# Reordering the tensor engine's turn in the relational layer: per-relation output products delayed into the following turn, with row picks, turn-backs and loop peeling rearranged around them

A Trainium2 kernel in raw Bass, reviewed for correctness before it was run.

## The reference

~~~python
import numpy as np
import jax
import jax.numpy as jnp
def _softmax(x, axis=-1):
    return jax.nn.softmax(x, axis=axis)
def _gelu(x):
    return jax.nn.gelu(x, approximate=True)
def _silu(x):
    return jax.nn.silu(x)
def _sigmoid(x):
    return jax.nn.sigmoid(x)
def _layernorm(x, axis=-1, eps=1e-05):
    m = jnp.mean(x, axis=axis, keepdims=True)
    v = jnp.var(x, axis=axis, keepdims=True)
    return (x - m) / jnp.sqrt(v + eps)
def _scatter_add(tgt, idx, src, axis=0):
    return tgt.at[idx].add(src)
def _segment_sum(src, seg, n):
    return jax.ops.segment_sum(src, seg, n)
kernel_name = 'mk_gnn_preln_d4_gnn_r32_aec227'
def setup_inputs(seed: int=0):
    np.random.seed(seed)
    _w = jnp.asarray
    def _rec_inputs():
        import jax
        import jax.numpy as jnp
        _gk = jax.random.key(seed)
        x = -0.000202 + 1 * jax.random.normal(jax.random.fold_in(_gk, 1), (3125, 64), jnp.float32)
        _s = jax.random.randint(jax.random.fold_in(_gk, 2), (50000,), 0, 3125, jnp.int32)
        _d = jax.random.randint(jax.random.fold_in(_gk, 3), (50000,), 0, 3125, jnp.int32)
        _loop = jnp.arange(3125, dtype=jnp.int32)
        src = jnp.concatenate([_s, _d, _loop])
        dst = jnp.concatenate([_d, _s, _loop])
        _o = jnp.argsort(dst, stable=True)
        src = src[_o]
        dst = dst[_o]
        edge_attr_8 = 0.000254156 + 0.999948 * jax.random.normal(jax.random.fold_in(_gk, 12), (103125, 8), jnp.float32)
        edge_type_16 = jax.random.randint(jax.random.fold_in(_gk, 14), (103125,), 0, 16, jnp.int32)
        return (x, src, dst, edge_attr_8, edge_type_16)
    x, src, dst, edge_attr_8, edge_type_16 = _rec_inputs()
    def _L0_gnn_setup():
        import jax, jax.numpy as jnp
        import numpy as np
        N = 3125
        E = 50000
        DIN = 64
        DOUT = 64
        EPS = 1e-12
        def _sage_conv(x, src, dst, Wl, bl, Wr):
            agg = jax.ops.segment_sum(x[src], dst, num_segments=N)
            return agg @ Wl.T + bl + x @ Wr.T
        key = jax.random.key(seed)
        ks = jax.random.split(key, 10)
        x = jax.random.normal(ks[0], (N, DIN), dtype=jnp.float32)
        edge_index = jax.random.randint(ks[1], (2, E), 0, N, dtype=jnp.int32)
        edge_feature = jax.random.normal(ks[2], (E, 8), dtype=jnp.float32)
        s_in = 1.0 / np.sqrt(DIN)
        s_out = 1.0 / np.sqrt(DOUT)
        W1l = jax.random.uniform(ks[3], (DOUT, DIN), jnp.float32, -s_in, s_in)
        b1l = jax.random.uniform(ks[4], (DOUT,), jnp.float32, -s_in, s_in)
        W1r = jax.random.uniform(ks[5], (DOUT, DIN), jnp.float32, -s_in, s_in)
        W2l = jax.random.uniform(ks[6], (DOUT, DOUT), jnp.float32, -s_out, s_out)
        b2l = jax.random.uniform(ks[7], (DOUT,), jnp.float32, -s_out, s_out)
        W2r = jax.random.uniform(ks[8], (DOUT, DOUT), jnp.float32, -s_out, s_out)
        return {'x': x, 'edge_index': edge_index, 'edge_feature': edge_feature, 'W1l': W1l, 'b1l': b1l, 'W1r': W1r, 'W2l': W2l, 'b2l': b2l, 'W2r': W2r}
    _L0_gnn_all = _L0_gnn_setup()
    _L0_gnn_in = {k: v for k, v in _L0_gnn_all.items() if k in ('W1l', 'b1l', 'W1r', 'W2l', 'b2l', 'W2r')}
    del _L0_gnn_all
    def _L1_gnn_setup():
        import jax, jax.numpy as jnp
        import numpy as np
        N_NODES = 50000
        N_EDGES = 25000
        D_IN = 64
        D_OUT = 64
        NUM_RELS = 16
        key = jax.random.key(seed)
        k1, k2, k3, k4, k5 = jax.random.split(key, 5)
        feat = jax.random.normal(k1, (N_NODES, D_IN), dtype=jnp.float32)
        weight = jax.random.normal(k2, (NUM_RELS, D_IN, D_OUT), dtype=jnp.float32) * 0.05
        src = jax.random.randint(k3, (N_EDGES,), 0, N_NODES, dtype=jnp.int32)
        dst = jax.random.randint(k4, (N_EDGES,), 0, N_NODES, dtype=jnp.int32)
        etypes = jax.random.randint(k5, (N_EDGES,), 0, NUM_RELS, dtype=jnp.int32)
        return {'feat': feat, 'weight': weight, 'src': src, 'dst': dst, 'etypes': etypes}
    _L1_gnn_all = _L1_gnn_setup()
    _L1_gnn_in = {k: v for k, v in _L1_gnn_all.items() if k in ('weight',)}
    del _L1_gnn_all
    def _L2_gnn_setup():
        import jax, jax.numpy as jnp
        import numpy as np
        N_NODES = 50000
        N_EDGES = 25000
        D = 64
        NEG_SLOPE = 0.2
        def _gat_conv(x, src, dst, W, a_src, a_dst, b, n_nodes):
            h = x @ W
            alpha_s = h @ a_src
            alpha_d = h @ a_dst
            e = alpha_s[src] + alpha_d[dst]
            e = jnp.where(e > 0, e, NEG_SLOPE * e)
            m = jax.ops.segment_max(e, dst, num_segments=n_nodes)
            m = jnp.where(jnp.isfinite(m), m, 0.0)
            ex = jnp.exp(e - m[dst])
            s = jax.ops.segment_sum(ex, dst, num_segments=n_nodes)
            alpha = ex / (s[dst] + 1e-16)
            out = jax.ops.segment_sum(alpha[:, None] * h[src], dst, num_segments=n_nodes)
            return out + b
        def _add_self_loops(edge_index, n_nodes):
            loop = jnp.arange(n_nodes, dtype=edge_index.dtype)
            src = jnp.concatenate([edge_index[0], loop])
            dst = jnp.concatenate([edge_index[1], loop])
            return (src, dst)
        key = jax.random.key(seed)
        ks = jax.random.split(key, 16)
        x = jax.random.normal(ks[0], (N_NODES, D), dtype=jnp.float32)
        edge_index = jax.random.randint(ks[1], (2, N_EDGES), 0, N_NODES, dtype=jnp.int32)
        sc = 1.0 / np.sqrt(D)
        def lin(k):
            return jax.random.uniform(k, (D, D), jnp.float32, -sc, sc)
        def att(k):
            return jax.random.uniform(k, (D,), jnp.float32, -sc, sc)
        return {'x': x, 'edge_index': edge_index, 'W1': lin(ks[2]), 'a1s': att(ks[3]), 'a1d': att(ks[4]), 'b1': jnp.zeros((D,), jnp.float32), 'W2': lin(ks[5]), 'a2s': att(ks[6]), 'a2d': att(ks[7]), 'b2': jnp.zeros((D,), jnp.float32), 'W3': lin(ks[8]), 'a3s': att(ks[9]), 'a3d': att(ks[10]), 'b3': jnp.zeros((D,), jnp.float32)}
    _L2_gnn_all = _L2_gnn_setup()
    _L2_gnn_in = {k: v for k, v in _L2_gnn_all.items() if k in ('W1', 'a1s', 'a1d', 'b1', 'W2', 'a2s', 'a2d', 'b2', 'W3', 'a3s', 'a3d', 'b3')}
    del _L2_gnn_all
    def _L3_gnn_setup():
        import jax, jax.numpy as jnp
        import numpy as np
        N_NODES = 3125
        IN_DIM = 64
        HID = 64
        N_EDGES = 50000
        EPS = 1e-05
        SLOPE = 0.01
        def _glorot(key, shape):
            fan_in, fan_out = (shape[1], shape[0])
            lim = jnp.sqrt(6.0 / (fan_in + fan_out))
            return jax.random.uniform(key, shape, jnp.float32, -lim, lim)
        def _sage_mean(h, src, dst, W_self, W_neigh, b):
            msg_sum = jax.ops.segment_sum(h[src], dst, num_segments=N_NODES)
            deg = jax.ops.segment_sum(jnp.ones_like(dst, jnp.float32), dst, num_segments=N_NODES)
            h_neigh = msg_sum / jnp.maximum(deg, 1.0)[:, None]
            return h @ W_self.T + h_neigh @ W_neigh.T + b
        def _bn(h, gamma, beta):
            mu = jnp.mean(h, axis=0)
            var = jnp.mean(jnp.square(h - mu), axis=0)
            return (h - mu) * jax.lax.rsqrt(var + EPS) * gamma + beta
        key = jax.random.key(seed)
        ks = jax.random.split(key, 8)
        x = jax.random.normal(ks[0], (N_NODES, IN_DIM), jnp.float32)
        src = jax.random.randint(ks[1], (N_EDGES,), 0, N_NODES, jnp.int32)
        dst = jax.random.randint(ks[2], (N_EDGES,), 0, N_NODES, jnp.int32)
        edge_index = jnp.stack([src, dst])
        return {'x': x, 'edge_index': edge_index, 'W_self1': _glorot(ks[3], (HID, IN_DIM)), 'W_neigh1': _glorot(ks[4], (HID, IN_DIM)), 'b1': jnp.zeros((HID,), jnp.float32), 'gamma1': jnp.ones((HID,), jnp.float32), 'beta1': jnp.zeros((HID,), jnp.float32), 'W_self2': _glorot(ks[5], (HID, HID)), 'W_neigh2': _glorot(ks[6], (HID, HID)), 'b2': jnp.zeros((HID,), jnp.float32), 'gamma2': jnp.ones((HID,), jnp.float32), 'beta2': jnp.zeros((HID,), jnp.float32)}
    _L3_gnn_all = _L3_gnn_setup()
    _L3_gnn_in = {k: v for k, v in _L3_gnn_all.items() if k in ('W_self1', 'W_neigh1', 'b1', 'gamma1', 'beta1', 'W_self2', 'W_neigh2', 'b2', 'gamma2', 'beta2')}
    del _L3_gnn_all
    return {'x': x, 'src': src, 'dst': dst, 'edge_attr_8': edge_attr_8, 'edge_type_16': edge_type_16, 'L0_gnn_W1l': _L0_gnn_in['W1l'], 'L0_gnn_b1l': _L0_gnn_in['b1l'], 'L0_gnn_W1r': _L0_gnn_in['W1r'], 'L0_gnn_W2l': _L0_gnn_in['W2l'], 'L0_gnn_b2l': _L0_gnn_in['b2l'], 'L0_gnn_W2r': _L0_gnn_in['W2r'], 'L1_gnn_weight': _L1_gnn_in['weight'], 'L2_gnn_W1': _L2_gnn_in['W1'], 'L2_gnn_a1s': _L2_gnn_in['a1s'], 'L2_gnn_a1d': _L2_gnn_in['a1d'], 'L2_gnn_b1': _L2_gnn_in['b1'], 'L2_gnn_W2': _L2_gnn_in['W2'], 'L2_gnn_a2s': _L2_gnn_in['a2s'], 'L2_gnn_a2d': _L2_gnn_in['a2d'], 'L2_gnn_b2': _L2_gnn_in['b2'], 'L2_gnn_W3': _L2_gnn_in['W3'], 'L2_gnn_a3s': _L2_gnn_in['a3s'], 'L2_gnn_a3d': _L2_gnn_in['a3d'], 'L2_gnn_b3': _L2_gnn_in['b3'], 'L3_gnn_W_self1': _L3_gnn_in['W_self1'], 'L3_gnn_W_neigh1': _L3_gnn_in['W_neigh1'], 'L3_gnn_b1': _L3_gnn_in['b1'], 'L3_gnn_gamma1': _L3_gnn_in['gamma1'], 'L3_gnn_beta1': _L3_gnn_in['beta1'], 'L3_gnn_W_self2': _L3_gnn_in['W_self2'], 'L3_gnn_W_neigh2': _L3_gnn_in['W_neigh2'], 'L3_gnn_b2': _L3_gnn_in['b2'], 'L3_gnn_gamma2': _L3_gnn_in['gamma2'], 'L3_gnn_beta2': _L3_gnn_in['beta2']}
def reference(x, src, dst, edge_attr_8, edge_type_16, L0_gnn_W1l, L0_gnn_b1l, L0_gnn_W1r, L0_gnn_W2l, L0_gnn_b2l, L0_gnn_W2r, L1_gnn_weight, L2_gnn_W1, L2_gnn_a1s, L2_gnn_a1d, L2_gnn_b1, L2_gnn_W2, L2_gnn_a2s, L2_gnn_a2d, L2_gnn_b2, L2_gnn_W3, L2_gnn_a3s, L2_gnn_a3d, L2_gnn_b3, L3_gnn_W_self1, L3_gnn_W_neigh1, L3_gnn_b1, L3_gnn_gamma1, L3_gnn_beta1, L3_gnn_W_self2, L3_gnn_W_neigh2, L3_gnn_b2, L3_gnn_gamma2, L3_gnn_beta2):
    import jax
    import jax.numpy as jnp
    def _L0_gnn_ref(x, edge_index, edge_feature, W1l, b1l, W1r, W2l, b2l, W2r):
        import jax, jax.numpy as jnp
        import numpy as np
        N = 3125
        E = 50000
        DIN = 64
        DOUT = 64
        EPS = 1e-12
        def _sage_conv(x, src, dst, Wl, bl, Wr):
            agg = jax.ops.segment_sum(x[src], dst, num_segments=N)
            return agg @ Wl.T + bl + x @ Wr.T
        src, dst = (edge_index[0], edge_index[1])
        h = _sage_conv(x, src, dst, W1l, b1l, W1r)
        h = jax.nn.relu(h)
        nrm = jnp.linalg.norm(h, axis=-1, keepdims=True)
        h = h / jnp.maximum(nrm, EPS)
        out = _sage_conv(h, src, dst, W2l, b2l, W2r)
        return out
    def _L1_gnn_ref(feat, weight, src, dst, etypes):
        import jax, jax.numpy as jnp
        import numpy as np
        N_NODES = 50000
        N_EDGES = 25000
        D_IN = 64
        D_OUT = 64
        NUM_RELS = 16
        num_rels = weight.shape[0]
        h_src = feat[src]
        msg = jnp.zeros((h_src.shape[0], weight.shape[2]), dtype=feat.dtype)
        for r in range(num_rels):
            mask = etypes == r
            msg = msg + h_src * mask[:, None].astype(feat.dtype) @ weight[r]
        out = jax.ops.segment_sum(msg, dst, num_segments=feat.shape[0])
        return out
    def _L2_gnn_ref(x, edge_index, W1, a1s, a1d, b1, W2, a2s, a2d, b2, W3, a3s, a3d, b3):
        import jax, jax.numpy as jnp
        import numpy as np
        N_NODES = 50000
        N_EDGES = 25000
        D = 64
        NEG_SLOPE = 0.2
        def _gat_conv(x, src, dst, W, a_src, a_dst, b, n_nodes):
            h = x @ W
            alpha_s = h @ a_src
            alpha_d = h @ a_dst
            e = alpha_s[src] + alpha_d[dst]
            e = jnp.where(e > 0, e, NEG_SLOPE * e)
            m = jax.ops.segment_max(e, dst, num_segments=n_nodes)
            m = jnp.where(jnp.isfinite(m), m, 0.0)
            ex = jnp.exp(e - m[dst])
            s = jax.ops.segment_sum(ex, dst, num_segments=n_nodes)
            alpha = ex / (s[dst] + 1e-16)
            out = jax.ops.segment_sum(alpha[:, None] * h[src], dst, num_segments=n_nodes)
            return out + b
        def _add_self_loops(edge_index, n_nodes):
            loop = jnp.arange(n_nodes, dtype=edge_index.dtype)
            src = jnp.concatenate([edge_index[0], loop])
            dst = jnp.concatenate([edge_index[1], loop])
            return (src, dst)
        n = x.shape[0]
        src, dst = _add_self_loops(edge_index, n)
        h = _gat_conv(x, src, dst, W1, a1s, a1d, b1, n)
        h = jax.nn.relu(h)
        h = _gat_conv(h, src, dst, W2, a2s, a2d, b2, n)
        h = jax.nn.relu(h)
        return _gat_conv(h, src, dst, W3, a3s, a3d, b3, n)
    def _L3_gnn_ref(x, edge_index, W_self1, W_neigh1, b1, gamma1, beta1, W_self2, W_neigh2, b2, gamma2, beta2):
        import jax, jax.numpy as jnp
        import numpy as np
        N_NODES = 3125
        IN_DIM = 64
        HID = 64
        N_EDGES = 50000
        EPS = 1e-05
        SLOPE = 0.01
        def _glorot(key, shape):
            fan_in, fan_out = (shape[1], shape[0])
            lim = jnp.sqrt(6.0 / (fan_in + fan_out))
            return jax.random.uniform(key, shape, jnp.float32, -lim, lim)
        def _sage_mean(h, src, dst, W_self, W_neigh, b):
            msg_sum = jax.ops.segment_sum(h[src], dst, num_segments=N_NODES)
            deg = jax.ops.segment_sum(jnp.ones_like(dst, jnp.float32), dst, num_segments=N_NODES)
            h_neigh = msg_sum / jnp.maximum(deg, 1.0)[:, None]
            return h @ W_self.T + h_neigh @ W_neigh.T + b
        def _bn(h, gamma, beta):
            mu = jnp.mean(h, axis=0)
            var = jnp.mean(jnp.square(h - mu), axis=0)
            return (h - mu) * jax.lax.rsqrt(var + EPS) * gamma + beta
        src, dst = (edge_index[0], edge_index[1])
        h = _sage_mean(x, src, dst, W_self1, W_neigh1, b1)
        h = jax.nn.leaky_relu(_bn(h, gamma1, beta1), SLOPE)
        h = _sage_mean(h, src, dst, W_self2, W_neigh2, b2)
        h = jax.nn.leaky_relu(_bn(h, gamma2, beta2), SLOPE)
        return h
    edge_index = jnp.stack([src, dst])
    h = jnp.maximum(_layernorm(x, axis=-1), 0.0)
    x = x + _L0_gnn_ref(h, edge_index, edge_attr_8, L0_gnn_W1l, L0_gnn_b1l, L0_gnn_W1r, L0_gnn_W2l, L0_gnn_b2l, L0_gnn_W2r)
    h = jnp.maximum(_layernorm(x, axis=-1), 0.0)
    x = x + _L1_gnn_ref(h, L1_gnn_weight, src, dst, edge_type_16)
    h = jnp.maximum(_layernorm(x, axis=-1), 0.0)
    x = x + _L2_gnn_ref(h, edge_index, L2_gnn_W1, L2_gnn_a1s, L2_gnn_a1d, L2_gnn_b1, L2_gnn_W2, L2_gnn_a2s, L2_gnn_a2d, L2_gnn_b2, L2_gnn_W3, L2_gnn_a3s, L2_gnn_a3d, L2_gnn_b3)
    h = jnp.maximum(_layernorm(x, axis=-1), 0.0)
    x = x + _L3_gnn_ref(h, edge_index, L3_gnn_W_self1, L3_gnn_W_neigh1, L3_gnn_b1, L3_gnn_gamma1, L3_gnn_beta1, L3_gnn_W_self2, L3_gnn_W_neigh2, L3_gnn_b2, L3_gnn_gamma2, L3_gnn_beta2)
    return x
_drawn_inputs = setup_inputs
def setup_inputs(seed=0):
    import zlib
    import numpy as np
    out = dict(_drawn_inputs(seed))
    spreads = {'L2_gnn_b1': (0.0, 0.8),
     'L2_gnn_b2': (0.0, 0.757),
     'L2_gnn_b3': (0.0, 0.282),
     'L3_gnn_b1': (0.0, 2.0),
     'L3_gnn_gamma1': (1.0, 0.6),
     'L3_gnn_beta1': (0.0, 0.548),
     'L3_gnn_b2': (0.0, 2.0),
     'L3_gnn_gamma2': (1.0, 0.6),
     'L3_gnn_beta2': (0.0, 0.449)}
    factors = {'L0_gnn_b1l': 5.374,
     'L2_gnn_W1': 5.837,
     'L2_gnn_a1s': 8.0,
     'L2_gnn_a1d': 64.0,
     'L2_gnn_W2': 4.089,
     'L2_gnn_a2s': 8.0,
     'L2_gnn_a2d': 8.0,
     'L2_gnn_W3': 2.906,
     'L2_gnn_a3s': 8.0,
     'L2_gnn_a3d': 8.0}
    for name, (base, spread) in spreads.items():
        noise = np.random.default_rng([zlib.crc32(name.encode()), seed]).standard_normal(out[name].shape)
        drawn = base * np.exp(spread * noise) if base else spread * noise
        out[name] = jnp.asarray(drawn.astype(out[name].dtype))
    for name, factor in factors.items():
        out[name] = (out[name] * factor).astype(out[name].dtype)
    return out
~~~

## The kernel before

This version passed the check below.

Parts that the change does not touch are left out, as marked.

~~~python
import concourse.bass as bass
from concourse import mybir
from contextlib import ExitStack
FP32 = mybir.dt.float32
FP16 = mybir.dt.float16
BF16 = mybir.dt.bfloat16
I32 = mybir.dt.int32
U32 = mybir.dt.uint32
ALU = mybir.AluOpType
ACT = mybir.ActivationFunctionType
AX = mybir.AxisListType
N = 3125
D = 64
E = 103125
P = 125
NT = N // P
NC = 5
TC = NT // NC
CW = N // NC
ET = 128
GT = 4
GE = ET * GT
ACT_TILES = 2
GB = -(-E // GE)
SIX = 6
G = -(-GB // SIX) * SIX
TURNS = G // SIX
assert GB % 2 == 0 and TURNS % 2 == 0
W = 20
AW = N + W + (N + W) % 2
R = 16
KEY_BASE = 1024
SELECTS = 5
OFFSETS = (0, 1, 4, 2, 3, 5)
FETCHED = {0: 0, 1: 1, 3: 2, 4: 3}
PICKED = {2: 0, 5: 1}
TAIL = 20
PAD_DST = 1 << 20
MAGIC = 12582912.0
LO_SCALE = 2048.0
LN_EPS = 1e-5
RING = TC
POOL_SLOTS = [1, 3]
MATS = ["L0_W1l", "L0_W1r", "L0_W2l", "L0_W2r", "G_W1", "G_W2", "G_W3", "S_self1", "S_neigh1", "S_self2", "S_neigh2"]
VECS = ["L0_b1", "L0_b2", "G_as1", "G_as2", "G_as3", "G_ad1", "G_ad2", "G_ad3", "G_b1", "G_b2", "G_b3",
# ... lines 46 to 54 left out
def gnn(nc, x_in, dst_groups, src_groups, src_tiles, dst_tiles, type_tiles, mats_in, vecs_in, rel_in, out):
    ctx = ExitStack()
    with ctx:
        names = set()
        def sem(name, scope=None):
            assert name not in names, name
            names.add(name)
            return (scope or ctx).enter_context(nc.semaphore(name))
        def sb(name, shape, dt, scope=None):
            return (scope or ctx).enter_context(nc.sbuf_tensor(name, shape, dt))
# ... lines 65 to 73 left out
        psum = ctx.enter_context(nc.psum_tensor("psum", [128, 8, 512], FP32))
# ... lines 75 to 91 left out
        key_table = nc.dram_tensor("key_table", [2 * 128, GE], FP16, kind="Internal").ap()
# ... lines 93 to 213 left out
        passes = nc.values_load(npass[0:1, 0:1], min_val=1, max_val=N // W + 1)
        with nc.Fori(0, passes):
            with nc.Block() as block:
                @block.vector
                def _(dve):
# ... lines 219 to 238 left out
                    one_hots(1, 1)
                    with dve.Fori(1, GB // 2) as i:
                        for half in range(2):
                            dve.wait_ge(s_outer, 2 * i + half - 1)
# ... lines 243 to 246 left out
                def _(pool):
                    def add_window(g, half):
                        base = pool.value_load(base_row[0:1, bass.ds(g, 1)], min_val=0, max_val=N)
                        pool.wait_ge(s_window, g + 1)
                        if not (isinstance(g, int) and g == 0):
                            pool.wait_ge(s_added, g)
                        win = adj[:, :, bass.ds(base, W)]
# ... lines 254 to 256 left out
                    add_window(1, 1)
                    with pool.Fori(1, GB // 2) as i:
                        for half in range(2):
                            add_window(2 * i + half, half)
                    pool.wait_ge(s_added, GB)
                @block.scalar
                def _(act):
# ... lines 264 to 268 left out
                    def relus(g, half):
                        act.wait_ge(s_sq, g + 1)
                        act.activation(src_hot[:, half, 0:ACT_TILES, :], square[:, half, :, :], ACT.Relu, bias=1.0,
                                       scale=-2.0).then_inc(s_src, 1)
                    def copy_window(g, half, first):
                        act.wait_ge(s_outer, g + 1)
                        if not first:
                            act.wait_ge(s_added, g - 1)
                        act.activation(window[:, half, :], psum[0:P, half, 0:W * NT], ACT.Copy).then_inc(s_window, 1)
# ... lines 278 to 280 left out
                    relus(1, 1)
                    def groups(i, first):
                        for half in range(2):
                            g = 2 * i + half
                            act.wait_ge(s_src, g - 1)
                            one_hots(g, half)
                            copy_window(g - 2, half, first)
                            relus(g, half)
                    groups(1, True)
                    with act.Fori(2, GB // 2) as i:
                        groups(i, False)
                    copy_window(GB - 2, 0, False)
                    copy_window(GB - 1, 1, False)
                @block.tensor
                def _(pe):
# ... lines 296 to 303 left out
                    group(1, 1)
                    with pe.Fori(1, GB // 2) as i:
                        g = 2 * i
                        pe.wait_ge(s_window, g - 1)
# ... lines 308 to 315 left out
        def layer_norm_relu(tag, h, tmp, loops=None, dmas=()):
            s_c, s_var, s_std = sem(tag + "_ln_chain"), sem(tag + "_ln_var"), sem(tag + "_ln_std")
            with nc.Block() as block:
                if dmas:
                    s_moved = sem(tag + "_moved")
                    @block.sync
                    def _(sp):
                        for to, origin in dmas:
                            sp.dma_start(to, origin).then_inc(s_moved, 16)
                        sp.wait_ge(s_moved, 16 * len(dmas))
                if loops is not None:
                    s_loops = sem(tag + "_self_loops")
                    @block.gpsimd
                    def _(pool):
                        flat = adj[:, :, :].rearrange("p t n -> p (t n)")
                        for lo, hi in ((0, TAIL), (TAIL, NT)):
                            if lo == TAIL:
                                pool.wait_ge(s_reload, 16)
                            with pool.Fori(lo, hi) as t:
                                own = flat[:, bass.ds(t * (AW + P), P)]
                                pool.tensor_tensor(own, own, ident[0:P, 0:P], loops).then_inc(s_loops, 1)
# ... lines 337 to 351 left out
                def _(act):
                    act.wait_ge(s_var, 1)
                    act.activation(stat[:, 2, :], stat[:, 1, :], ACT.Sqrt).then_inc(s_std, 1)
        def sage_layer(tag, h, hT, agg, parts, scale, z, bias, w_agg, w_self, mean, after_chunk=None, column_sums=False):
            s_scaled, s_high, s_split, s_t, s_tc, s_agg, s_aggc, s_z, s_zc, s_c = (sem(f"{tag}_{n}") for n in (
                "features_scaled", "high_parts_ready", "parts_ready", "transposed", "transpose_copied", "aggregated", "aggregate_copied", "projected",
# ... lines 358 to 360 left out
            with nc.Block() as block:
                @block.vector
                def _(dve):
# ... lines 364 to 377 left out
                    for c in range(NC):
# ... lines 379 to 386 left out
                        else:
                            v.tensor_tensor(zc, pa, over_tiles(bias, TC), ALU.add).then_inc(s_zc, 1)
                        if after_chunk is not None:
                            dve.wait_ge(s_zc, c + 1)
                            after_chunk(link, slice(c * TC, (c + 1) * TC))
# ... lines 392 to 461 left out
        adj_saved = nc.dram_tensor("adj_saved", [P, (NT - TAIL) * AW], FP16, kind="Internal").ap()
# ... lines 463 to 475 left out
        with ExitStack() as scope:
# ... lines 477 to 487 left out
            sage_layer("l0a", h[:, :, :], hT, agg, parts, None, z[:, :, :], vec0("L0_b1"), mat("L0_W1l", 128),
                       mat("L0_W1r"), False, after_chunk=relu_and_squares)
            s_c, s_nrm = sem("l0_norm_chain"), sem("l0_norm")
            with nc.Block() as block:
# ... lines 492 to 502 left out
            sage_layer("l0b", h[:, :, :], hT, agg, parts, None, z[:, :, :], vec0("L0_b2"), mat("L0_W2l", 128),
                       mat("L0_W2r"), False)
            add_residual(nc, sem("l0_residual"), x_sb, z)
        x_saved = nc.dram_tensor("x_saved", [P, NT * D], FP32, kind="Internal").ap()
        x_flat = x_sb[:, :, :].rearrange("p t d -> p (t d)")
        h_parts = x_flat.bitcast(FP16).rearrange("p (t d) -> p t d", d=2 * D)
        table = nc.dram_tensor("h_table", [N, 2 * D], FP16, kind="Internal").ap()
# ... lines 510 to 535 left out
        with ExitStack() as scope:
            RW = R * W
# ... lines 538 to 597 left out
            ENG = mybir.EngineType
            LAST = TURNS - 1
            FREED = {k: pos + 1 for pos, k in FETCHED.items()}
            def static(j, value):
                return isinstance(j, int) and j == value
            with nc.Fori(0, passes):
                with nc.Block() as block:
                    @block.sync
                    def _(sp):
                        def keys(j, half):
                            rows = key_table[bass.ds(SIX * j + SIX + 4, 2), :].rearrange("(o g) e -> o (g e)", o=1)
                            sp.dma_start(key_row[0:P, half * 2 * GE:(half + 1) * 2 * GE], rows.to_broadcast([P, 2 * GE]))\
                                .then_inc(s_key, 16)
                        keys(0, 0)
                        sp.wait_ge(s_key, 16)
                        keys(1, 1)
                        with sp.Fori(1, TURNS // 2 - 1) as q:
                            for half in range(2):
                                sp.wait_ge(s_sel, NT * (2 * q - 1 + half) + 1)
                                keys(2 * q + half, half)
                        sp.wait_ge(s_sel, NT * (TURNS - 3) + 1)
                        keys(TURNS - 2, 0)
                    @block.gpsimd
                    def _(pool):
                        def gather(to, index, done):
                            for t in range(GT):
                                pool.indirect_dma_start(
                                    out=to[:, t, :], out_offset=None, in_=table[:, :],
                                    in_offset=bass.IndirectOffsetOnAxis(ap=index[:, t:t + 1], axis=0),
                                ).then_inc(done, 16)
                        def fetch(j, half):
                            if not static(j, 1):
                                pool.wait_ge(s_ix, j - 1)
                            for k in range(4):
                                pool.wait_ge(s_z, SIX * (j - 1) + FREED[k])
                                pool.sem_inc(s_tick, 1)
                                gather(got[:, k, :, :], idx[:, half, k * GT:(k + 1) * GT], s_got[k])
                        pool.tensor_copy(idx[:, 0, :], src_tab[:, 0:4 * GT]).then_inc(s_ix0, 1)
                        pool.tensor_copy(idx_first[:, :], src_tab[:, 4 * GT:6 * GT]).then_inc(s_ix0, 1)
                        pool.tensor_copy(idx[:, 1, :], src_tab[:, SIX * GT:(SIX + 4) * GT]).then_inc(s_ix0, 1)
                        pool.wait_ge(s_ix0, 3)
                        pool.sem_inc(s_tick, 1)
                        for k in range(2):
                            gather(got[:, k, :, :], idx[:, 0, k * GT:(k + 1) * GT], s_got[k])
                        gather(pair_pick[:, 0, :, :], idx_first[:, 0:GT], s_first[0])
                        for k in range(2, 4):
                            gather(got[:, k, :, :], idx[:, 0, k * GT:(k + 1) * GT], s_got[k])
                        gather(pair_pick[:, 1, :, :], idx_first[:, GT:2 * GT], s_first[1])
                        fetch(1, 1)
                        with nc.Fori(1, TURNS // 2, engines=[ENG.Pool], head_slot={ENG.Pool: 0}) as q:
                            fetch(2 * q, 0)
                            fetch(2 * q + 1, 1)
                    @block.scalar
                    def _(act):
                        def square(j, pos):
                            slot = pos % 3
                            act.activation(hot[:, slot, 0, :], rf[:, :], ACT.Square, scale=-1.0,
                                           bias=col_tab[:, bass.ds(j * (SIX * GT) + OFFSETS[pos] * GT, 1)]).then_inc(s_asq, 1)
                        def relu(j, pos):
                            slot = pos % 3
                            act.wait_ge(s_asq, SIX * j + pos + 1)
                            act.activation(hot[:, slot, 0, :], hot[:, slot, 0, :], ACT.Relu, scale=-2.0, bias=1.0)\
                               .then_inc(s_ahot, 1)
                        idx_flat = idx[:, :, :].rearrange("p h c -> p (h c)")
                        def indices(j):
                            act.activation(idx_flat[:, bass.ds((j % 2) * (4 * GT), 4 * GT)],
                                           src_tab[:, bass.ds((j + 2) * (SIX * GT), 4 * GT)], ACT.Copy).then_inc(s_ix, 1)
                        def picked_T_out(j):
                            act.wait_ge(s_selmm, NT * j)
                            for k in range(2):
                                act.activation(picked_T[:, k, :], psum[:, 3 + k, :], ACT.Copy).then_inc(s_pT, 1)
                        def picked_out(j):
                            for k in range(2):
                                act.wait_ge(s_turned, 2 * (j - 1) + k + 1)
                                act.activation(pair_pick[:, k, :, :].rearrange("p t d -> p (t d)"),
                                               psum[:, 5 + k, :], ACT.Copy).then_inc(s_picked, 1)
                        def z_out(j, pos):
                            act.wait_ge(s_z, SIX * j + pos + 1)
                            if pos == 0 and not static(j, 0):
                                act.wait_ge(s_sum, j)
                            act.activation(zs[:, :, pos, :], psum[:, pos % 2, 0:RW].rearrange("p (r w) -> p r w", w=W),
                                           ACT.Copy).then_inc(s_zs, 1)
                        def turn(j, indexed):
                            for pos in range(SIX):
                                if pos == 0 and not static(j, 0):
                                    picked_T_out(j)
                                if pos == 1 and not static(j, 0):
                                    picked_out(j)
                                later = (j, pos + 2) if pos + 2 < SIX else (j + 1, pos + 2 - SIX)
                                if not (static(j, LAST) and pos + 2 >= SIX):
                                    square(*later)
                                z_out(j, pos)
                                if pos == 4 and indexed:
                                    indices(j)
                                if not (static(j, LAST) and pos + 2 >= SIX):
                                    relu(*later)
                        act.wait_ge(s_gc, 7)
                        for pos in range(2):
                            square(0, pos)
                            relu(0, pos)
                        turn(0, True)
                        with nc.Fori(1, LAST - 1, engines=[ENG.Activation], head_slot={ENG.Activation: 0}) as j:
                            turn(j, True)
                        turn(LAST - 1, False)
                        turn(LAST, False)
                    @block.tensor
                    def _(pe):
                        def z(j, pos):
                            n = SIX * j + pos
                            slot, bank = pos % 3, pos % 2
                            pe.wait_ge(s_hot, n + 1)
                            pe.wait_ge(s_ahot, n + 1)
                            if pos in FETCHED:
                                pe.wait_ge(s_got[FETCHED[pos]], 16 * GT * (j + 1))
                                rows = got[:, FETCHED[pos], :, :]
                            else:
                                if static(j, 0):
                                    pe.wait_ge(s_first[PICKED[pos]], 16 * GT)
                                else:
                                    pe.wait_ge(s_picked, 2 * (j - 1) + PICKED[pos] + 1)
                                rows = pair_pick[:, PICKED[pos], :, :]
                            if not (static(j, 0) and pos < 2):
                                pe.wait_ge(s_zs, n - 1)
                            for t in range(GT):
                                last = pe.matmul(psum[:, bank, 0:RW], rows[:, t, :], hot[:, slot, t, :],
                                                 start=(t == 0), stop=(t == GT - 1))
                            last.then_inc(s_z, 1)
                        def outputs(j):
                            pe.wait_ge(s_zs, SIX * j + SIX)
                            if not static(j, 0):
                                pe.wait_ge(s_added, SIX * j)
                            for r in range(R):
                                last = pe.matmul(psum[0:D, 2, 0:SIX * W], rel[:, r, :],
                                                 zs[:, r, :, :].rearrange("p a w -> p (a w)"), start=(r == 0),
                                                 stop=(r == R - 1))
                            last.then_inc(s_sum, 1)
                        def pick(j, lo, hi):
                            for k in range(lo, hi):
                                if k % 2 == 0:
                                    pe.wait_ge(s_sel, NT * j + min(k + 2, NT))
                                for t in range(2):
                                    last = pe.matmul(psum[:, 3 + t, :], h_parts[:, k, :],
                                                     select[0:P, k % SELECTS, t * GE:(t + 1) * GE],
                                                     start=(k == 0), stop=(k == NT - 1), skip_group_check=True)
                                last.then_inc(s_selmm, 1)
                        def turned(j):
                            for k in range(2):
                                pe.wait_ge(s_pT, 2 * (j - 1) + k + 1)
                                for t in range(GT):
                                    edge = slice(t * ET, (t + 1) * ET)
                                    last = pe.matmul(psum[:, 5 + k, edge], picked_T[:, k, edge], ident16[:, :],
                                                     start=True, stop=True)
                                last.then_inc(s_turned, 1)
                        def turn(j):
                            for pos, lo, hi in ((0, 0, 4), (1, 4, 8), (2, 8, 12), (3, 12, 18), (4, 18, 22), (5, 22, NT)):
                                z(j, pos)
                                if pos == 0 and not static(j, 0):
                                    turned(j)
                                if not static(j, LAST):
                                    pick(j, lo, hi)
                            outputs(j)
                        turn(0)
                        with nc.Fori(1, LAST, engines=[ENG.PE], head_slot={ENG.PE: 0}) as j:
                            turn(j)
                        turn(LAST)
                    @block.vector
                    def _(dve):
                        v = nc.vector
                        link = Chain(dve, s_gc)
                        def hots(j, pos):
                            n = SIX * j + pos
                            if not (isinstance(j, int) and n < 3):
                                dve.wait_ge(s_z, n - 2)
                            for t in range(1, GT):
                                last = v.tensor_scalar(hot[:, pos % 3, t, :], rf[:, :],
                                                       col_tab[:, bass.ds(j * (SIX * GT) + OFFSETS[pos] * GT + t, 1)],
                                                       None, ALU.is_equal)
                            last.then_inc(s_hot, 1)
                        def selects(j, lo, hi):
                            if static(j, LAST):
                                return
                            for k in range(lo, hi):
                                if k % 2 == 0 and not (static(j, 0) and k < 4):
                                    dve.wait_ge(s_selmm, NT * j + min(k + 2, NT) - SELECTS)
                                keys = key_row[0:P, bass.ds((j % 2) * (2 * GE), 2 * GE)]
                                v.tensor_scalar(select[0:P, k % SELECTS, :], keys, node_key[:, k:k + 1],
                                                None, ALU.is_equal).then_inc(s_sel, 1)
                        def base_of(j, pos):
                            return dve.value_load(base_row[0:1, bass.ds(SIX * j + OFFSETS[pos], 1)], min_val=0, max_val=N)
                        def add_window(j, pos, base):
                            if pos == 0:
                                dve.wait_ge(s_sum, j + 1)
                            if not static(SIX * j + pos, 0):
                                dve.wait_ge(s_added, SIX * j + pos)
                            win = aggT[:, bass.ds(base, W)]
                            v.tensor_tensor(win, win, psum[0:D, 2, pos * W:(pos + 1) * W], ALU.add).then_inc(s_added, 1)
                        def turn(j):
                            if not static(j, LAST):
                                dve.wait_ge(s_key, 16 * (j + 1))
                            selects(j, 0, 4)
                            hots(j, 1)
                            selects(j, 4, 8)
                            hots(j, 2)
                            for pos in range(SIX):
                                if not static(j, 0):
                                    base = base_of(j - 1, pos)
                                selects(j, 8 + pos, 9 + pos)
                                if not static(j, 0):
                                    add_window(j - 1, pos, base)
                                if pos == 3:
                                    hots(j, 3)
                            selects(j, 14, 18)
                            hots(j, 4)
                            selects(j, 18, 22)
                            hots(j, 5)
                            selects(j, 22, NT)
                            if not static(j, LAST):
                                hots(j + 1, 0)
                        link(v.tensor_scalar(base_row[:, :], basef_row[:, :], pass_off[0:1, 0:1], float(N), ALU.add, ALU.min))
                        link(v.tensor_scalar(dw_tab, d_tab, pass_off[:, 0:1], None, ALU.subtract))
                        link(v.tensor_scalar(col_tab[:, :], dw_tab, 0.0, None, ALU.is_ge))
                        link(v.scalar_tensor_tensor(col_tab[:, :], dw_tab, float(W), col_tab[:, :], ALU.is_lt, ALU.mult))
                        link(v.scalar_tensor_tensor(dw_tab, dw_tab, 1.0, type_tab, ALU.add, ALU.add))
                        link(v.tensor_tensor(col_tab[:, :], col_tab[:, :], dw_tab, ALU.mult))
                        link(v.tensor_scalar(col_tab[:, :], col_tab[:, :], -1.0, None, ALU.add))
                        hots(0, 0)
                        turn(0)
                        with nc.Fori(1, LAST, engines=[ENG.DVE], head_slot={ENG.DVE: 0}) as j:
                            turn(j)
                        turn(LAST)
                        for pos in range(SIX):
                            add_window(LAST, pos, base_of(LAST, pos))
                        link(v.tensor_scalar(pass_off[:, :], pass_off[:, :], float(W), None, ALU.add))
                        dve.wait_ge(s_added, G)
                nc.all_engine_barrier()
                nc.gpsimd.dma_reset()
                nc.all_engine_barrier()
                for s in (s_gc, s_ix0, s_ix, s_tick, s_hot, s_asq, s_ahot, s_z, s_zs, s_sum, s_added, s_sel, s_selmm, s_picked,
                          s_pT, s_turned, *s_got, *s_first, s_key):
                    nc.sync.sem_clear(s)
                nc.all_engine_barrier()
            s_t, s_x, s_xb = sem("l1_agg_transposed"), sem("l1_x_added"), sem("l1_x_back")
            with nc.Block() as block:
                @block.sync
                def _(sp):
                    sp.dma_start(x_flat, x_saved).then_inc(s_xb, 16)
                    sp.dma_start(adj_tail, adj_saved).then_inc(s_reload, 16)
                @block.tensor
                def _(pe):
                    for c in range(NC):
                        if c >= 2:
                            pe.wait_ge(s_x, c - 1)
                        for t in range(TC):
                            node = c * CW + t * P
                            last = pe.transpose(psum[0:P, c % 2, t * D:(t + 1) * D], aggT[:, node:node + P], ident[0:D, 0:D])
                        last.then_inc(s_t, 1)
                @block.vector
                def _(dve):
                    dve.wait_ge(s_xb, 16)
                    for c in range(NC):
                        dve.wait_ge(s_t, c + 1)
                        tiles = slice(c * TC, (c + 1) * TC)
                        part = psum[0:P, c % 2, 0:TC * D].rearrange("p (t d) -> p t d", d=D)
                        nc.vector.tensor_tensor(x_sb[:, tiles, :], x_sb[:, tiles, :], part, ALU.add).then_inc(s_x, 1)
                    dve.wait_ge(s_x, NC)
        edge_scope.close()
        vecs = sb("vecs", [P, len(VECS) - 2, D], FP32)
        with ExitStack() as scope:
            o_all = sb("gat_o", [P, NT, D + 1], FP32, scope)
            hx = sb("gat_hx", [P, NT, D + 1], FP32, scope)
            ring = sb("gat_ring", [P, RING, CW], FP32, scope)
            rrow = sb("gat_rows", [P, 2, 2, CW], FP32, scope)
            oT = sb("gat_oT", [D + 1, CW], FP32, scope)
            row_table = nc.dram_tensor("row_table", [NC, 2 * CW], FP32, kind="Internal").ap()
            rT = sb("gat_rT", [4 * TC, P], FP32, scope)
            node = sb("gat_node", [P, 7, NT], FP32, scope)
            rr = sb("gat_shifts", [P, NC, 2, TC], FP32, scope)
            ext = sb("gat_ext", [P, 8], FP32, scope)
            ones16 = sb("ones16", [P, 2], FP16, scope)
            h_in = o_all[:, :, 0:D]
            tmp = ring[:, :, :].rearrange("p a b -> p (a b)")[:, 0:NT * D].rearrange("p (t d) -> p t d", d=D)
            layer_norm_relu("l2", h_in, tmp, ALU.add, dmas=[
                (x_saved, x_flat), (vecs[:, :, :], vecs_in[:, 2 * D:].to_broadcast([P, (len(VECS) - 2) * D]))])
            s_back = sem("x_back")
            gat_sems = {}
            def gat_sem(name):
                if name not in gat_sems:
                    gat_sems[name] = sem(name)
                return gat_sems[name]
# ... lines 887 to 902 left out
        with ExitStack() as scope:
# ... lines 904 to 910 left out
            bound_col = sb("l3_bound_col", [128, 2], FP32, scope)
            def batch_norm_lrelu(tag, gamma, beta, scale_next=False):
                s_c, s_sq, s_sumsq, s_var, s_std = (sem(f"{tag}_{n}") for n in (
                    "bn_chain", "bn_squares", "bn_sum_squares", "bn_var", "bn_std"))
# ... lines 915 to 977 left out
def gat_layer(nc, sem, b):
# ... lines 979 to 1047 left out
    def max_step(dve, k, out, dst):
        if isinstance(k, int) and k == 0:
            return nc.vector.tensor_scalar(out, adj[:, 0, dst], a_unit[:, 0:1], None, ALU.min)
        return nc.vector.scalar_tensor_tensor(out, adj[:, bass.ds(k, 1), dst].rearrange("p a q -> p (a q)"),
                                              a_unit[:, bass.ds(k, 1)], out, ALU.min, ALU.max)
    def shifts(link, first, count):
        tiles = slice(first * TC, (first + count) * TC)
        m, log, ad = m_max[:, tiles], m_log[:, tiles], a_d[:, tiles]
        v3 = lambda ap: ap.rearrange("p (c t) -> p c t", t=TC)
        r1, r2 = (rr[:, first:first + count, k, :] for k in range(2))
        v = nc.vector
        link(v.tensor_scalar(m, m, -0.5, ext[:, 4:5], ALU.add, ALU.mult))
# ... lines 1060 to 1063 left out
    with nc.Block() as block:
        @block.vector
        def _(dve):
            v = nc.vector
            both = slice(0, 2 * CW)
            max_step(dve, 0, mx, both).then_inc(s_m, 1)
            with dve.Fori(1, NT) as k:
                dve.wait_ge(s_m, k)
                max_step(dve, k, mx, both).then_inc(s_m, 1)
# ... lines 1073 to 1096 left out
        def _(pe):
            if b["layer"] == 0:
                pe.wait_ge(s_one, 1)
            first, last_k = b["layer"] * NT // 3, (b["layer"] + 1) * NT // 3 - 1
            def degrees(k):
                for t in range(NT):
                    last = pe.matmul(psum[0:P, 7, t:t + 1], adj[:, bass.ds(k, 1), t * P:(t + 1) * P]
                                     .rearrange("p a q -> p (a q)"), b["ones16"][:, 0:1],
                                     start=(isinstance(k, int) and k == first and t == 0),
                                     stop=(isinstance(k, int) and k == last_k and t == NT - 1), skip_group_check=True)
                return last
            degrees(first)
            with pe.Fori(first + 1, last_k) as k:
                degrees(k)
            degrees(last_k).then_inc(s_deg, 1)
# ... lines 1112 to 1136 left out
    LAG = 2
    def pool_slots(c):
        return list(range(RING)) if c + 2 < NC else [1, 3]
    def dve_slots(c):
        return [s for s in range(RING) if s not in pool_slots(c)]
    def turn(slots, c, i, s):
        return sum(len(slots(a)) for a in range(c)) * (NT // RING) + i * len(slots(c)) + slots(c).index(s) + 1
    with nc.Block() as block:
# ... lines 1145 to 1155 left out
        def _(dve):
            v = nc.vector
            link = Chain(dve, s_nc)
            def exponent(c, k, s):
                n = c * NT + k
                if not (c == 0 and isinstance(k, int)):
                    dve.wait_ge(s_mm, n - RING + 1)
                v.scalar_tensor_tensor(ring[:, s, :], rrow[:, c % 2, 1, :], k_s[:, bass.ds(k, 1)], rrow[:, c % 2, 0, :],
# ... lines 1164 to 1171 left out
            def next_max(c, k):
                if c + 2 >= NC:
                    return
                if not (isinstance(k, int) and k == 0):
                    dve.wait_ge(s_next, c * NT + k)
                elif c > 0:
                    dve.wait_ge(s_next, c * NT)
                half = c % 2
                max_step(dve, k, mx[:, half * CW:(half + 1) * CW], slice((c + 2) * CW, (c + 3) * CW)).then_inc(s_next, 1)
            def turns(c, lo, hi):
                with dve.Fori(lo, hi) as i:
                    for s in range(RING):
                        exponent(c, i * RING + s, s)
# ... lines 1185 to 1209 left out
        def _(pool):
            for c in range(NC):
                def mask(k, s):
                    pool.wait_ge(s_exp, c * NT + k + 1)
                    pool.tensor_tensor(ring[:, s, :], ring[:, s, :], adj[:, bass.ds(k, 1), c * CW:(c + 1) * CW]
                                       .rearrange("p a q -> p (a q)"), ALU.mult).then_inc(s_wp, 1)
                with pool.Fori(0, NT // RING) as i:
                    for s in pool_slots(c):
                        mask(i * RING + s, s)
        @block.scalar
        def _(act):
            def exp(c, i, s):
                k = i * RING + s
                act.wait_ge(s_pre, c * NT + k + 1)
                if s in pool_slots(c):
                    act.activation(ring[:, s, :], ring[:, s, :], ACT.Relu, scale=-1.0,
                                   bias=neg_a_s[:, bass.ds(k, 1)]).then_inc(s_bound, 1)
                    act.wait_ge(s_bound, turn(pool_slots, c, i, s))
                    act.activation(ring[:, s, :], ring[:, s, :], ACT.Exp, scale=-1.0).then_inc(s_exp, 1)
                else:
# ... lines 1230 to 1233 left out
            def sums_in(c):
                act.wait_ge(s_ot, c + 1)
                act.activation(o_all[:, c * TC:(c + 1) * TC, :],
                               psum[0:P, 6, 0:TC * (D + 1)].rearrange("p (t d) -> p t d", d=D + 1), ACT.Copy).then_inc(s_oc, 1)
            def turns(c, lo, hi):
                with act.Fori(lo, hi) as i:
                    for s in range(RING):
                        exp(c, i, s)
# ... lines 1242 to 1261 left out
        def _(pe):
            def product(c, k):
                i, s = divmod(k, RING)
                if s in pool_slots(c):
                    pe.wait_ge(s_wp, turn(pool_slots, c, i, s))
                else:
                    pe.wait_ge(s_w, turn(dve_slots, c, i, s))
                o = blocks(2 * (c % 2))
                for out_part, weights in ((o[0:D + 1, 0:4, 0:P], tiled(ring[:, s, 0:4 * P])),
# ... lines 1271 to 1326 left out
def kernel(**inputs):
# ... lines 1328 to 1356 left out
    arrays = {"in_" + k: np.ascontiguousarray(v) for k, v in arrays.items()}
    nc = bacc.Bacc("TRN2", target_bir_lowering=False, num_devices=1)
    args = [nc.dram_tensor(k, v.shape, mybir.dt.from_np(v.dtype), kind="ExternalInput").ap() for k, v in arrays.items()]
    out = nc.dram_tensor("out", (P, NT, D), FP32, kind="ExternalOutput").ap()
# ... lines 1361 to 1364 left out
~~~

## The change

The tensor engine used to end each turn with `outputs(j)`, which waits for the scalar engine to evacuate the last `z` product and leaves the array idle. The new order runs `outputs(j - 1)` inside turn `j`, after the first `z` product and the first four pick steps, so that this work covers the evacuation. Turn 1 is peeled so that the first `outputs` call can omit its `s_added` wait, and `outputs(LAST)` follows the last turn.

~~~diff
--- before.py
+++ after.py
@@ -721,11 +721,11 @@
                             for t in range(GT):
                                 last = pe.matmul(psum[:, bank, 0:RW], rows[:, t, :], hot[:, slot, t, :],
                                                  start=(t == 0), stop=(t == GT - 1))
                             last.then_inc(s_z, 1)
-                        def outputs(j):
+                        def outputs(j, first=False):
                             pe.wait_ge(s_zs, SIX * j + SIX)
-                            if not static(j, 0):
+                            if not first:
                                 pe.wait_ge(s_added, SIX * j)
                             for r in range(R):
                                 last = pe.matmul(psum[0:D, 2, 0:SIX * W], rel[:, r, :],
                                                  zs[:, r, :, :].rearrange("p a w -> p (a w)"), start=(r == 0),
@@ -750,17 +750,19 @@
                                 last.then_inc(s_turned, 1)
                         def turn(j):
                             for pos, lo, hi in ((0, 0, 4), (1, 4, 8), (2, 8, 12), (3, 12, 18), (4, 18, 22), (5, 22, NT)):
                                 z(j, pos)
+                                if not static(j, LAST):
+                                    pick(j, lo, hi)
                                 if pos == 0 and not static(j, 0):
                                     turned(j)
-                                if not static(j, LAST):
-                                    pick(j, lo, hi)
-                            outputs(j)
+                                    outputs(j - 1, static(j, 1))
                         turn(0)
-                        with nc.Fori(1, LAST, engines=[ENG.PE], head_slot={ENG.PE: 0}) as j:
+                        turn(1)
+                        with nc.Fori(2, LAST, engines=[ENG.PE], head_slot={ENG.PE: 0}) as j:
                             turn(j)
                         turn(LAST)
+                        outputs(LAST)
                     @block.vector
                     def _(dve):
                         v = nc.vector
                         link = Chain(dve, s_gc)
~~~

## The check

The check is the build for the chip, then a run in the instruction-level simulator with its race detector on. The run must end, and the outputs must be finite and agree with the reference within bounds. The ways it can end:

A. it passes
B. a data race: two accesses to the same memory (SBUF, PSUM or DRAM) that nothing orders, a PSUM bank conflict among them
C. a semaphore race: a wait that different increments can meet, or an increment or clear that is not ordered with a wait and can change what the wait sees
D. deadlock or hang: instructions wait on each other for ever, whether the build finds the cycle, the simulator stops, or the run times out
E. NaN or inf turns up in an output or on the way
F. wrong values: finite, but they differ from the reference by more than the check allows
G. a read of memory that was never written or still holds another tile's data, or an access out of bounds
H. the build refuses the kernel: no space, an operand or instruction that the hardware rules do not allow, or a check of the builder such as low-precision accumulation
I. the chip stops the program with an error

## The review, before the run

Sizes: `GB` is 202, `G` is 204, `TURNS` is 34 and `LAST` is 33. `NT` is 25.

**Banks 3 and 4 (pick accumulators).** The tensor engine writes them in `pick`, with `start=(k == 0)` overwriting. The scalar engine reads them in `picked_T_out(j)`, copying `psum[:, 3 + k, :]` to `picked_T` after `act.wait_ge(s_selmm, NT * j)`. That wait orders the copy after the picks of turn j-1. The opposite direction, copy before the next overwrite, needs an order too, such as the tensor engine's wait on `s_pT`.

The only such wait is `pe.wait_ge(s_pT, 2 * (j - 1) + k + 1)` in `turned(j)`. Before the change `turned(j)` stood ahead of `pick(j, 0, 4)` and so protected both banks. Now `pick(j, lo, hi)` comes first.

Other chains that might still order the two, at j = 1:
- `z(1, 0)` waits for `s_hot` 7, `s_ahot` 7, `s_got[0]` 128 and `s_zs` 5. On the scalar engine, `s_ahot` 7 is `relu(1, 0)` and `s_zs` 5 is `z_out(0, 4)`. Both are in turn 0 at pos 4, before `picked_T_out(1)`.
- `pick(1, 0, 4)` waits for `s_sel` 27 and then 29. The vector engine's `selects(1, 0, 4)` wait on `s_key` 32 and on `s_selmm` 22 and 24. `hots(1, 0)` waits on `s_z` 4. None follows an `s_pT` increment.
- The gathers wait on `s_z` and, from turn 2 on, on `s_ix`; the key load of turn 1 waits on `s_key`, the later ones on `s_sel`. Neither passes through the copy.

So the `k == 0` matmuls of turn 1 and the scalar copies of banks 3 and 4 are unordered. They are also close in time. After pick 24 of turn 0 the scalar engine may still owe `z_out(0, 5)` and `relu(1, 1)`, then two 512-column copies. The tensor engine has only four 320-column matmuls before it overwrites. The Trainium skill's PSUM page says that a TensorE write and a ScalarE access to one bank and quadrant at once is a collision that the hardware does not arbitrate. The same order recurs in every turn from 1 to 32. Turn 33 has no pick.

**Deadlock.** `turned(j)` needs `picked_T_out(j)`, which needs only picks of j-1 and earlier scalar work. `outputs(j-1)` needs `s_zs` 6j, from `z_out(j-1, 5)`, and `s_added` 6(j-1), from vector turn j-1. `z_out(j, 0)` waits `s_sum` j, and nothing ahead of `outputs(j-1)` needs that copy. `selects(j, 8, 9)` waits for `s_selmm` 25j+5, which comes from pick k = 4 after `z(j, 1)`. `z(j, 1)` needs `hots(j, 1)`, already issued. No cycle.

**`zs`.** `outputs(j-1)` reads it after `s_zs` 6j. `z_out(j, 0)` overwrites it only after `s_sum` j. Safe.

**Bank 2.** `outputs(j-1)` waits `s_added` 6(j-1), which covers all six adds of j-2. `outputs(0)` has no predecessor and `static(1, 1)` skips the wait. `outputs(LAST)` waits 198. Safe.

**Banks 0 and 1.** `z` still waits `s_zs` n-1, so each bank is evacuated before reuse. Safe.

**Banks 5 and 6, `pair_pick`.** Still ordered by `s_turned`, `s_picked` and the `s_zs` waits, with `turned(j)` before `z(j, 2)`. Safe.

**Counts.** Static turns 0 and 1, loop 2 to 32 and static 33 give 34 turns. `outputs` runs for 0 to 32 inside turns 1 to 33 and once more for 33, so `s_sum` reaches 34. `s_selmm` reaches 33·25, and `s_added` 204. Each wait on these three is met by one engine's increments in order, so there is no semaphore ambiguity in them.

**Shapes and numerics.** Operands, dtypes and accumulation order within each group are unchanged.

The place that deserves the least trust is `pick(j, 0, 4)` ahead of `turned(j)`: the overwrite of banks 3 and 4 has lost its wait on the scalar copy. If the race detector missed it, wrong picked rows would follow.

A 4%, B 88%, C 1%, D 2%, E 1%, F 3%, G 0.5%, H 0.5%, I 0%.

Forecast: B

## The result

The version failed with a data race.

~~~text
PsumBankConflict: PSUM bank conflict (core 0): PE WRITE(psum) and the earlier Activation READ(psum) both use PSUM bank 3, partitions 0-31, and nothing orders them: the earlier instruction is Activation instruction #872 and engine PE is only synchronized with Activation instructions through #868. Two engines may not access one 2048-byte PSUM bank within the same 32-partition quadrant at the same time, reads included and whether or not their bytes overlap (here partitions 0-127 on Activation and 0-127 on PE): the bank is one single-ported RAM per partition and the hardware does not arbitrate. On trn2 the NEFF runs to completion and NRT reports TRAINIUM_NC_ERROR_TYPE_PSUM_COLLISION (NRT_EXEC_COMPLETED_WITH_ERR, code 1004), a colliding read can return corrupted data and a colliding Activation or DVE write is mostly dropped; measured for every pairing of a PE write, an Activation read or write and a DVE read or write in one block, clean across quadrants and across banks. Order the two with a semaphore wait, or put them on different banks. (neuron-cc's scheduler fences such pairs, in a pass concourse does not run; Tile serializes the accesses to each PSUM bank.)
Prior Instruction I-2103 : ACT Activation wait:S[l1_select_used]>=R[Activation_tmp_2100] out=[dt.float16@l1_picked_T_set:[[1024, 128], [1, 512]]] in=[dt.float32@psum_set+1536:[[4096, 128], [1, 512]], 0, 1, 0] func=ActivationFunctionType.Copy  update:S[l1_picked_T_copied]++1
Current Instruction I-2417 :  PE Matmult wait:S[l1_select_ready]>=27 out=[dt.float32@psum_set+1536:[[4096, 128], [1, 512]]] in=[dt.float16@adj_set+62920:[[78650, 125], [1, 512]], dt.float16@x_sb_set:[[3200, 125], [1, 128]]] start_tensor_calc=True stop_tensor_calc=False tile_size=(128, 128) tile_position=(0, 0) 
~~~

## The repair

A later version passed the same check. Against the failing version:

~~~diff
--- before.py
+++ after.py
@@ -743,25 +743,32 @@
                         def turned(j):
                             for k in range(2):
                                 pe.wait_ge(s_pT, 2 * (j - 1) + k + 1)
                                 for t in range(GT):
                                     edge = slice(t * ET, (t + 1) * ET)
                                     last = pe.matmul(psum[:, 5 + k, edge], picked_T[:, k, edge], ident16[:, :],
                                                      start=True, stop=True)
                                 last.then_inc(s_turned, 1)
                         def turn(j):
-                            for pos, lo, hi in ((0, 0, 4), (1, 4, 8), (2, 8, 12), (3, 12, 18), (4, 18, 22), (5, 22, NT)):
+                            z(j, 0)
+                            z(j, 1)
+                            if not static(j, 0):
+                                turned(j)
+                            if not static(j, LAST):
+                                pick(j, 0, 4)
+                            if not static(j, 0):
+                                outputs(j - 1, static(j, 1))
+                            if not static(j, LAST):
+                                pick(j, 4, 10)
+                            for pos, lo, hi in ((2, 10, 14), (3, 14, 18), (4, 18, 22), (5, 22, NT)):
                                 z(j, pos)
                                 if not static(j, LAST):
                                     pick(j, lo, hi)
-                                if pos == 0 and not static(j, 0):
-                                    turned(j)
-                                    outputs(j - 1, static(j, 1))
                         turn(0)
                         turn(1)
                         with nc.Fori(2, LAST, engines=[ENG.PE], head_slot={ENG.PE: 0}) as j:
                             turn(j)
                         turn(LAST)
                         outputs(LAST)
                     @block.vector
                     def _(dve):
                         v = nc.vector
~~~

## Which parts matter

Each of these was run through the same check:

- only the part of the repair at lines 752 to 752 (from `for pos, lo, hi in ((0, 0, 4), (1, 4, 8), (2, 8, 12), (3, 12, 18), (4,`) of the failing version: passed the check
- only the part of the repair at lines 756 to 758 (from `if pos == 0 and not static(j, 0):`) of the failing version: failed with a data race, as before

## Why

**The fault.** In the failing version the tensor engine's `turn(j)` runs `z(j, pos)`, then `pick(j, lo, hi)`, and only then `turned(j)` when `pos == 0`. At `k == 0`, `pick` overwrites banks 3 and 4 through `psum[:, 3 + t, :]` with `start=(k == 0)`. Those banks hold the sums of turn j-1 until the scalar engine's `picked_T_out(j)` copies `psum[:, 3 + k, :]` out. The copies increment `s_pT`, and the only wait on it is `pe.wait_ge(s_pT, 2 * (j - 1) + k + 1)` inside `turned(j)`. Before the change that wait preceded the picks. Now it follows the first four.

**How the message comes about.** The matmul waits for `S[l1_select_ready]>=27` and has `start_tensor_calc=True`. `NT * j + min(k + 2, NT)` gives 27 for j = 1, k = 0, so it is the first pick of the static turn 1. Its output offset of 1536 is 3 · 512, which is bank 3.

The earlier instruction is a copy from bank 3 that increments `l1_picked_T_copied`. Its wait value sits in a register, so it is in the scalar loop. The copy for j = 2 would need `s_selmm` at 50, which the tensor engine has not reached, so this is trip j = 1.

The tensor engine's latest tie to the scalar engine is in `z(1, 0)`, which waits for `s_ahot` 7. The seventh increment is `relu(1, 0)`, issued at pos 4 of scalar turn 0. After it come `square(1, 1)`, `z_out(0, 5)`, `relu(1, 1)` and the bank 3 copy. That is four activations later, which agrees with #868 and #872 if the numbering counts activations only. The `s_sel` wait adds nothing: the vector engine's selects wait on `s_key` and `s_selmm`, not on the copy.

By reading, bank 4 has the same gap, and every turn from 1 to 32 has it too. The report stops at the first case.

**The repair.** The lines put in place of the loop header at 752 call `z(j, 0)`, `z(j, 1)`, `turned(j)` and then `pick(j, 0, 4)`. Both `s_pT` waits again precede the overwrite on the tensor engine's own queue. At j = 1 they wait for 1 and 2, which are the two copies. This restores the missing order, so it is a cure and does not merely quiet the checker.

The part runs decide which lines matter. The header part alone passed; with `pos` now starting at 2, the old `if pos == 0` block is dead. Removing lines 756 to 758 alone failed with a data race as before, since it leaves the picks with no wait on `s_pT` at all. Once the header part is in, that part is cleanup; alone it would drop the only calls of `turned` and of the delayed `outputs`.

The delay of `outputs` by a turn, its `first` argument and the peeled `turn(1)` are not the fault. They remain in the version that passed.

**Not settled.** No run separates the moved `turned(j)` from the early `z(j, 1)` and the new pick ranges 4–10, 10–14 and 14–18. By reading, keeping the old loop and placing `turned(j)` between `z(j, 0)` and `pick(j, 0, 4)` should be enough; not run. Nothing shown says what the delay gains in speed.

## On a chip

Yes, whenever the two accesses overlap in time: the Trainium skill's PSUM page says that a TensorE write and a ScalarE read on one bank and quadrant are not arbitrated, end the run with status 1004 and can give the reader wrong data. Even without a same-cycle collision, the code shows that an early `k == 0` matmul would replace sums that `picked_T_out` has yet to copy. Whether the timing on a chip would bring them together was not run.

## The review in hindsight

The forecast was right, and so was its cause. The deciding step was to take banks 3 and 4, ask for the order in both directions, and find that "The only such wait is `pe.wait_ge(s_pT, 2 * (j - 1) + k + 1)` in `turned(j)`", which the change had moved behind `pick(j, lo, hi)`.

The review then tested whether another chain still ordered the pair. It listed the waits of `z(1, 0)` and found that `s_ahot` 7 and `s_zs` 5 reach only pos 4 of scalar turn 0. That agrees with the report's gap between #868 and #872. It also named the `s_sel` wait of 27, which is the value on the reported matmul.

It cleared the delayed `outputs` for `zs` and bank 2, and the version that passed keeps that delay.

## What to carry to other kernels

When a change reorders calls on one engine, list the semaphore waits inside each moved call and ask which later writes relied on them. A wait placed for a read of one buffer can also be the only guard on the reuse of another, as the `s_pT` wait for `picked_T` guarded PSUM banks 3 and 4. For a PSUM bank reused each turn, find both orders: the copy after the last accumulation, and the next `start` matmul after the copy.
